# A change to a kernel

A Trainium2 kernel in Tile for eight cores. Each change is traced through the code before it is run; then its result is given, and at the end why.

## The inputs

From the reference program:

~~~python
kernel_name = 'mk_adj_resnorm_d2_adj_256_182b1b'
~~~

The reference program's inputs, by name, type and shape, before any split over the cores:

~~~text
x: bfloat16 [3327, 256]
adj: bfloat16 [3327, 3327]
L0_gnn_gat_W: bfloat16 [3, 256, 256]
L0_gnn_gat_a: bfloat16 [3, 512, 1]
L0_gnn_edge_Wih: bfloat16 [768, 256]
L0_gnn_edge_Whh: bfloat16 [768, 256]
L0_gnn_edge_bih: bfloat16 [768]
L0_gnn_edge_bhh: bfloat16 [768]
L0_gnn_node_Wih: bfloat16 [768, 256]
L0_gnn_node_Whh: bfloat16 [768, 256]
L0_gnn_node_bih: bfloat16 [768]
L0_gnn_node_bhh: bfloat16 [768]
L1_gnn_W: bfloat16 [4, 256, 64]
L1_gnn_a: bfloat16 [4, 128, 1]
~~~

## The kernel

This version passes the check below. Lines that stand in the diff are not repeated here, as marked.

~~~python
from contextlib import ExitStack
import numpy as np
import ml_dtypes
import concourse.bass as bass
import concourse.tile as tile
from concourse import mybir
from concourse.masks import make_identity
BF = mybir.dt.bfloat16
F32 = mybir.dt.float32
# ... lines 10 to 16 stand in the diff
B0 = -5.0
MAGIC = 12582912.0
def input_shard_spec():
    return {}
def bc(ap, shape):
    return ap.to_broadcast(shape)
def kernel(tc, ins, outs):
    nc = tc.nc
    V, S, G, T, SY = nc.vector, nc.scalar, nc.gpsimd, nc.tensor, nc.sync
    out = outs[0]
    adj, x_in = ins["adj"], ins["x"]
    pid = nc.partition_id()
    row0 = pid * NI
    tri = np.zeros((96, 480), np.float32)
    for h in range(3):
        for k2 in range(NB):
            for k in range(NB):
                w = max(k2 - k, 0)
                for g in range(4):
                    tri[h * NB + k2, h * 128 + g * NB + k] = w
                tri[h * NB + k2, 384 + h * NB + k] = w
    sel = np.zeros((96, 4), np.float32)
    sel2 = np.zeros((3, 384), np.float32)
    for h in range(3):
        sel[h * NB:(h + 1) * NB, h] = 1.0
        sel2[h, h * 128:(h + 1) * 128] = 1.0
    iot = np.broadcast_to(np.arange(NB, dtype=np.float32) + B0, (128, NB))
    c_tri = nc.inline_tensor(tri.astype(ml_dtypes.bfloat16), name="c_tri")
    c_sel = nc.inline_tensor(sel, name="c_sel")
    c_sel2 = nc.inline_tensor(sel2, name="c_sel2")
    c_iot = nc.inline_tensor(np.ascontiguousarray(iot).astype(ml_dtypes.bfloat16), name="c_iot")
    with ExitStack() as es_:
        sb = es_.enter_context(tc.sbuf_pool(name="sb", bufs=1))
        x1_ = ExitStack()
        p1 = x1_.enter_context(tc.sbuf_pool(name="p1", bufs=1))
        ident = sb.tile([128, 128], BF, name="ident")
        make_identity(nc, ident[:])
# ... lines 54 to 116 stand in the diff
        junk = p1.tile([128, D], F32, name="junk")
        for b in range(2):
            for w_ in range(2):
                for h in range(3):
                    V.tensor_tensor_reduce(out=junk[:], in0=W0[:, b, h, :], in1=a0[:, h, w_ * 256:(w_ + 1) * 256],
                                           scale=1.0, scalar=0.0, op0=ALU.mult, op1=ALU.add,
                                           accum_out=wa[:, b, w_ * 3 + h:w_ * 3 + h + 1])
        was = p1.tile([128, 2, 18], BF, name="was")
        wr = p1.tile([128, 2, 6], F32, name="wr")
        V.tensor_copy(was[:, :, 0:6], wa[:])
        V.tensor_tensor(out=wr[:], in0=wa[:], in1=was[:, :, 0:6], op=ALU.subtract)
        V.tensor_copy(was[:, :, 6:12], wr[:])
        V.tensor_tensor(out=wr[:], in0=wr[:], in1=was[:, :, 6:12], op=ALU.subtract)
        V.tensor_copy(was[:, :, 12:18], wr[:])
        xT = sb.tile([128, 2, NI], BF, name="xT")
        AT = sb.tile([128, NJ, NI], BF, name="AT")
        P = sb.tile([128, NJ, NI], BF, name="P")
        Z = sb.tile([128, NJ, NI], BF, name="Z")
        dbc = sb.tile([128, NI], BF, name="dbc")
        pzm = p1.tile([128, 4, 40], BF, name="pzm")
        PZ = p1.tile([128, NJ, 40], BF, name="PZ")
        E = sb.tile([128, NJ, 6], F32, name="E")
        em = sb.tile([128, 4, 6], F32, name="em")
        negc = sb.tile([128, 4], F32, name="negc")
        nsT = sb.tile([128, 2, NI], BF, name="nsT")
# ... lines 142 to 157 stand in the diff
            V.tensor_copy(us[:], up[:])
            V.tensor_tensor(out=u[:], in0=us[:, :, 0:6], in1=us[:, :, 6:12], op=ALU.add)
            V.tensor_tensor(out=u[:], in0=u[:], in1=us[:, :, 12:18], op=ALU.add)
            V.tensor_tensor(out=vv[:, :, 0, 0:3], in0=u[:, :, 0:3], in1=u[:, :, 3:6], op=ALU.subtract)
            V.tensor_tensor(out=vv[:, :, 0, 3:6], in0=u[:, :, 3:6], in1=u[:, :, 0:3], op=ALU.subtract)
            V.tensor_copy(vv[:, :, 1, 0:3], u[:, :, 3:6])
            V.tensor_copy(vv[:, :, 1, 3:6], u[:, :, 0:3])
            pz4 = pzm[:].rearrange("p t (w c) -> p t w c", w=2)
            V.memset(pzm[:], 0.0)
            V.memset(pz4[:, :, 0, 18:19], -1.0)
            V.memset(pz4[:, :, 1, 18:19], 1.0)
            for s_ in range(3):
                V.tensor_copy(pz4[:, :, :, 6 * s_:6 * s_ + 6], vv[:])
                if s_ < 2:
                    V.tensor_tensor(out=vv[:], in0=vv[:], in1=pz4[:, :, :, 6 * s_:6 * s_ + 6], op=ALU.subtract)
# ... lines 173 to 209 stand in the diff
            V.tensor_tensor(out=em[:], in0=es[:, :, 0:6], in1=es[:, :, 6:12], op=ALU.add)
            V.tensor_tensor(out=em[:], in0=em[:], in1=es[:, :, 12:18], op=ALU.add)
            V.tensor_copy(negc[:], es[:, :, 18])
            V.scalar_tensor_tensor(out=em[:], in0=em[:], scalar=0.2, in1=em[:], op0=ALU.mult, op1=ALU.max)
            gather(E, em, 6)
            nsp = [ps.tile([128, NI], F32, name=f"nsp{b}", tag=f"nsp{b}") for b in range(2)]
            for jt in range(NJ):
                for b in range(2):
                    T.matmul(nsp[b][:], lhsT=x[:, jt, b * 128:(b + 1) * 128], rhs=AT[:, jt, :], start=(jt == 0), stop=(jt == NJ - 1))
            for b in range(2):
                S.copy(nsT[:, b, :], nsp[b][:])
            for m in range(4):
                for b in range(2):
                    wp = ps.tile([128, 768], BF, name="wp", tag="tp", bufs=2)
                    for c in range(6):
                        T.transpose(wp[:, c * 128:(c + 1) * 128], WG[m][:, c, b * 128:(b + 1) * 128], ident[:])
                    S.copy(wT[m][:, b, :], wp[:])
            bp = ps.tile([128, 24], BF, name="bp", tag="mm", bufs=2)
            T.transpose(bp[:], braw[:], ident[0:24, 0:24])
            V.tensor_copy(bT[:], bp[:])
        x1_.close()
        x2_ = ExitStack()
        p2 = x2_.enter_context(tc.sbuf_pool(name="p2", bufs=1, reuse_waits="tile"))
        brz = sb.tile([128, 2, 4], F32, name="brz")
        for m in range(2):
            V.tensor_tensor(out=brz[:, m, :], in0=bT[:, 12 * m:12 * m + 4], in1=bT[:, 12 * m + 6:12 * m + 10], op=ALU.add)
        V.tensor_scalar(out=brz[:], in0=brz[:], scalar1=0.5, scalar2=None, op0=ALU.mult)
        wraw = p2.tile([128, 2, 264], BF, name="wraw")
        wext = sb.tile([128, 2, 265], BF, name="wext")
        wl = p2.tile([128, 2, 8], F32, name="wl")
        junk = p2.tile([128, 64], F32, name="junk2")
        for b in range(2):
            V.tensor_copy(wraw[:, b, 0:256], W1[:, b, :, :].rearrange("p h o -> p (h o)"))
            for w_ in range(2):
                for h in range(4):
                    V.tensor_tensor_reduce(out=junk[:, 0:64], in0=W1[:, b, h, :], in1=a1[:, h, 64 * w_:64 * w_ + 64],
                                           scale=1.0, scalar=0.0, op0=ALU.mult, op1=ALU.add,
                                           accum_out=wl[:, b, 4 * w_ + h:4 * w_ + h + 1])
        V.tensor_copy(wraw[:, :, 256:264], wl[:])
        onm = sb.tile([128, 128], BF, name="onm")
        V.memset(onm[:], 1.0 / 256)
        V.memset(wext[:, :, 264:265], 1.0 / 256)
        OHV = p2.tile([128, 3, 28, NB], BF, name="OHV")
        eqk = p2.tile([128, 3, NJ, NB], BF, name="eqk")
        OHS = p2.tile([128, NJ, 3 * NB], BF, name="OHS")
        OHT = [p2.tile([128, 7, 128], BF, name=f"OHT{h}") for h in range(3)]
        Th = [p2.tile([128, NI], BF, name=f"Th{h}") for h in range(3)]
        rdb = [p2.tile([128, NI], F32, name=f"rdb{h}") for h in range(3)]
        numT = p2.tile([128, 3, 2, NI], BF, name="numT")
        supT = p2.tile([128, 2, NI], BF, name="supT")
        yE = p2.tile([128, 2, NI], F32, name="yE")
        yT = sb.tile([128, 2, NI], BF, name="yT")
        def gru(ps, src, m, pre):
            wi, wh = wT[2 * m], wT[2 * m + 1]
            trz = p2.tile([128, 4, NI], BF, name=pre + "trz")
            nn = p2.tile([128, 2, NI], BF, name=pre + "nn")
            u1 = p2.tile([128, 2, NI], F32, name=pre + "u1")
            def mm(dst, w, rhs, c, st, sp):
                for b in range(2):
                    T.matmul(dst, lhsT=w[:, b, c * 128:(c + 1) * 128], rhs=rhs[:, b, :], start=st and b == 0, stop=sp and b == 1)
            for c in range(4):
                pp = ps.tile([128, NI], F32, name="gp", tag="gp", bufs=2)
                mm(pp[:], wh, xT, c, True, False)
                mm(pp[:], wi, src, c, False, True)
                S.activation(out=trz[:, c, :], in_=pp[:], func=AF.Tanh, scale=0.5, bias=brz[:, m, c:c + 1])
            for c in range(2):
                pg = ps.tile([128, NI], F32, name="gp", tag="gp", bufs=2)
                mm(pg[:], wh, xT, 4 + c, True, True)
                V.tensor_scalar(out=u1[:, c, :], in0=pg[:], scalar1=bT[:, 12 * m + 10 + c:12 * m + 11 + c], scalar2=0.5, op0=ALU.add, op1=ALU.mult)
                V.scalar_tensor_tensor(out=u1[:, c, :], in0=trz[:, c, :], scalar=1.0, in1=u1[:, c, :], op0=ALU.add, op1=ALU.mult)
                pi = ps.tile([128, NI], F32, name="gp", tag="gp", bufs=2)
                mm(pi[:], wi, src, 4 + c, True, True)
                V.tensor_tensor(out=u1[:, c, :], in0=u1[:, c, :], in1=pi[:], op=ALU.add)
                S.activation(out=nn[:, c, :], in_=u1[:, c, :], func=AF.Tanh, bias=bT[:, 12 * m + 4 + c:12 * m + 5 + c])
            w_ = p2.tile([128, 2, NI], BF, name=pre + "w")
            V.tensor_tensor(out=w_[:], in0=xT[:], in1=nn[:], op=ALU.subtract)
            V.scalar_tensor_tensor(out=w_[:], in0=trz[:, 2:4, :], scalar=1.0, in1=w_[:], op0=ALU.add, op1=ALU.mult)
            V.scalar_tensor_tensor(out=w_[:], in0=w_[:], scalar=0.5, in1=nn[:], op0=ALU.mult, op1=ALU.add)
            return w_
        kf = p2.tile([128, 3, NJ], F32, name="kf")
        ff = p2.tile([128, 3, NJ], F32, name="ff")
        kb = p2.tile([128, 3, NJ], BF, name="kb")
        vb = p2.tile([128, 3, NJ], BF, name="vb")
        Ep = E[:, :, 0:3].rearrange("p t c -> p c t")
        with tc.psum_pool(name="ps2", bufs=1) as ps:
            V.tensor_scalar(out=kf[:], in0=Ep, scalar1=1.0 / BW, scalar2=MAGIC, op0=ALU.mult, op1=ALU.add)
            V.tensor_scalar(out=kf[:], in0=kf[:], scalar1=MAGIC, scalar2=B0, op0=ALU.subtract, op1=ALU.max)
            V.tensor_scalar(out=kf[:], in0=kf[:], scalar1=B0 + NB - 1, scalar2=None, op0=ALU.min)
            V.tensor_copy(kb[:], kf[:])
            V.scalar_tensor_tensor(out=ff[:], in0=kf[:], scalar=-BW, in1=Ep, op0=ALU.mult, op1=ALU.add)
            V.tensor_scalar(out=ff[:], in0=ff[:], scalar1=BW / 2 + 0.5, scalar2=-BW / 2 - 0.5, op0=ALU.min, op1=ALU.max)
            S.activation(out=vb[:], in_=ff[:], func=AF.Exp)
            V.memset(OHV[:, :, 26:28, :], 0.0)
            for j0, j1 in ((0, 8), (8, 16), (16, 26)):
                n_ = j1 - j0
                sh = [128, 3, n_, NB]
                q_ = eqk[:, :, j0:j1, :]
                V.tensor_tensor(out=q_, in0=iota[:].unsqueeze(1).unsqueeze(1).to_broadcast(sh), in1=kb[:, :, j0:j1].unsqueeze(3).to_broadcast(sh), op=ALU.is_equal)
                v_ = vb[:, :, j0:j1].unsqueeze(3).to_broadcast(sh)
                V.tensor_tensor(out=OHS[:, j0:j1, :].rearrange("p t (h k) -> p h t k", h=3), in0=q_, in1=v_, op=ALU.mult)
                G.tensor_tensor(out=OHV[:, :, j0:j1, :], in0=q_, in1=v_, op=ALU.mult)
            sp = ps.tile([96, NI], F32, name="sp", tag="m0")
            for jt in range(NJ):
                T.matmul(sp[:], lhsT=OHS[:, jt, :], rhs=P[:, jt, :], start=(jt == 0), stop=(jt == NJ - 1))
            for h in range(3):
                op_ = ps.tile([128, 7, 128], BF, name="op_", tag="ph", bufs=2)
                for g in range(7):
                    T.transpose(op_[:, g, :], OHV[:, h, 4 * g:4 * g + 4, :].rearrange("p t k -> p (t k)"), ident[:])
                S.copy(OHT[h][:], op_[:])
            ind = p2.tile([96, NI], BF, name="ind")
            V.tensor_scalar(out=ind[:], in0=sp[:], scalar1=0.0, scalar2=None, op0=ALU.is_gt)
            for h in range(3):
                cp = ps.tile([128, NI], F32, name="cp", tag="gp", bufs=2)
                T.matmul(cp[:], lhsT=tri_s[:, h * 128:(h + 1) * 128], rhs=ind[:], start=True, stop=True)
                S.activation(out=Th[h][:], in_=cp[:], func=AF.Exp, scale=-BW)
            cp = ps.tile([128, NI], F32, name="cp", tag="gp", bufs=2)
            T.matmul(cp[0:96, :], lhsT=tri_s[:, 384:480], rhs=ind[:], start=True, stop=True)
            t96 = p2.tile([96, NI], F32, name="t96")
            S.activation(out=t96[:], in_=cp[0:96, :], func=AF.Exp, scale=-BW)
            V.tensor_tensor(out=t96[:], in0=t96[:], in1=sp[:], op=ALU.mult)
            dn = ps.tile([128, NI], F32, name="dn", tag="gp", bufs=2)
            T.matmul(dn[0:3, :], lhsT=sel_s[:, 0:3], rhs=t96[:], start=True, stop=True)
            rden = p2.tile([3, NI], F32, name="rden")
            V.tensor_scalar(out=rden[:], in0=dn[0:3, :], scalar1=1e-30, scalar2=3.0, op0=ALU.max, op1=ALU.mult)
            V.reciprocal(rden[:], rden[:])
            for h in range(3):
                rp = ps.tile([128, NI], F32, name="rp", tag="gp", bufs=2)
                T.matmul(rp[:], lhsT=sel2_s[:, h * 128:(h + 1) * 128], rhs=rden[:], start=True, stop=True)
                S.copy(rdb[h][:], rp[:])
            for h in range(3):
                npz = [ps.tile([128, NI], F32, name=f"np{b}", tag=f"m{b}") for b in range(2)]
                for k in range(13):
                    ph = ps.tile([128, 2, 512], F32, name="ph", tag="ph", bufs=2)
                    for q in range(2):
                        jt = 2 * k + q
                        g = 32 * (jt % 4)
                        T.matmul(ph[:, q, 0:NI], lhsT=OHT[h][g:g + 32, jt // 4, :], rhs=Th[h][g:g + 32, :], start=True, stop=True)
                    phs = p2.tile([128, 2, NI], BF, name="phs", tag="phs", bufs=3)
                    S.copy(phs[:], ph[:, :, 0:NI])
                    B = p2.tile([128, 2, NI], BF, name="B", tag="B", bufs=3)
                    V.tensor_tensor(out=B[:], in0=phs[:], in1=AT[:, 2 * k:2 * k + 2, :], op=ALU.mult)
                    for q in range(2):
                        jt = 2 * k + q
                        for b in range(2):
                            T.matmul(npz[b][:], lhsT=x[:, jt, b * 128:(b + 1) * 128], rhs=B[:, q, :], start=(jt == 0), stop=(jt == NJ - 1))
                for b in range(2):
                    V.tensor_tensor(out=numT[:, h, b, :], in0=npz[b][:], in1=rdb[h][:], op=ALU.mult)
            we = gru(ps, nsT, 0, "e")
            V.tensor_tensor(out=yE[:], in0=we[:], in1=dbc[:].unsqueeze(1).to_broadcast([128, 2, NI]), op=ALU.mult)
            V.tensor_tensor(out=yE[:], in0=yE[:], in1=xT[:], op=ALU.add)
            cw = ps.tile([128, 264], F32, name="cw", tag="gp", bufs=2)
            for b in range(2):
                T.matmul(cw[:], lhsT=onm[:], rhs=wraw[:, b, :], start=(b == 0), stop=(b == 1))
            for b in range(2):
                V.tensor_tensor(out=wext[:, b, 0:264], in0=wraw[:, b, :], in1=cw[:], op=ALU.subtract)
            for ob in range(2):
                su = ps.tile([128, NI], F32, name="su", tag="gp", bufs=2)
                for h in range(3):
                    for b in range(2):
                        T.matmul(su[:], lhsT=W0[:, b, h, ob * 128:(ob + 1) * 128], rhs=numT[:, h, b, :], start=(h == 0 and b == 0), stop=(h == 2 and b == 1))
                S.copy(supT[:, ob, :], su[:])
            wn = gru(ps, supT, 1, "n")
            yf = p2.tile([128, 2, NI], F32, name="yf")
            V.tensor_tensor(out=yf[:], in0=wn[:], in1=dbc[:].unsqueeze(1).to_broadcast([128, 2, NI]), op=ALU.mult)
# ... lines 374 to 379 stand in the diff
        PL = p3.tile([128, NJ, 268], BF, name="PL")
        gbc = p3.tile([128, 4, NI], BF, name="gbc")
# ... lines 382 to 411 stand in the diff
            V.tensor_scalar(out=sc[:], in0=sv[:], scalar1=60.0, scalar2=-60.0, op0=ALU.min, op1=ALU.max)
            dd = p3.tile([128, 4, 4], F32, name="dd")
            S.activation(out=dd[:], in_=sc[:, :, 4:8], func=AF.Exp, scale=0.2)
            gr = p3.tile([128, 4, 4], BF, name="gr")
            S.activation(out=gr[:], in_=sc[:, :, 0:4], func=AF.Exp, scale=-0.8)
            rr = p3.tile([128, 4, 4], F32, name="rr")
# ... lines 418 to 427 stand in the diff
            gather(PL, pl, 268)
# ... lines 429 to 442 stand in the diff
            S.activation(out=rall[:], in_=rall[:], func=AF.Exp, scale=0.8)
            acc = [ps.tile([128, 260], F32, name=f"acc{t}", tag=f"a{t}") for t in range(4)]
            for jt in range(NJ):
                M_ = p3.tile([128, 4, NI], BF, name="M_", tag="M_", bufs=3)
                for h in range(4):
# ... lines 448 to 477 stand in the diff
            [SY, S][r % 2].dma_start(out=out[r * NI:r * NI + 384, :].rearrange("(t p) d -> p t d", p=128), in_=OUT[:, 3 * r:3 * r + 3, :])
        ot4 = out[0:7 * NI, :].rearrange("(r c) d -> r c d", c=NI)
        S.dma_start(out=ot4[:, 384:400, :], in_=OUT[0:112, 24, :])
        S.dma_start(out=out[7 * NI + 384:7 * NI + 400, :], in_=OUT[112:128, 24, :])
        SY.dma_start(out=ot4[:, 400:416, :], in_=OUT[0:112, 25, :])
        SY.dma_start(out=out[7 * NI + 400:N, :], in_=OUT[112:127, 25, :])
~~~

## The check

Each version is built for the chip and then run in the instruction-level simulator with its race detector on. The run must end, and the outputs must be finite and agree with the reference within bounds. A version can fail by a data race, a semaphore race, a deadlock, NaN or inf, wrong values, a read of memory that it has not written, or a refusal by the build. The simulator fills memory that was never written with NaN and refuses most reads of bytes that still belong to an earlier tile. Tile gives a tile its slot at its first write; tiles of one tag take their slots in the order in which the code first writes them, while other ready work may be reordered; a deadlock over slots is found when the kernel is built.

## Change 1, to the kernel above

~~~diff
--- before.py
+++ after.py
@@ -10,7 +10,7 @@
 ALU = mybir.AluOpType
 AF = mybir.ActivationFunctionType
 N, D, NI, NJ = 3327, 256, 416, 26
-IT = [(0, 128), (128, 128), (256, 128), (384, 32)]
+IT = [0, 128, 256, 288]
 GROUPS = [list(range(8))]
 NB = 32
 BW = 72.0
@@ -54,63 +54,65 @@
         invid = sb.tile([128, 128], BF, name="invid")
         ones = p1.tile([128, 128], BF, name="ones")
         V.memset(ones[:], 1.0)
+        warm = p1.tile([128, NI], BF, name="warm")
+        V.memset(warm[:], 0.5)
         xl = p1.tile([128, 4, D], BF, name="xl")
-        V.memset(xl[:, 3, :], 0.0)
-        SY.dma_start(out=xl[:, 0:3, :], in_=x_in[bass.ds(row0, 384), :].rearrange("(t p) d -> p t d", p=128))
-        S.dma_start(out=xl[0:31, 3, :], in_=x_in[bass.ds(row0 + 384, 31), :])
+        A = p1.tile([128, 4, 3328], BF, name="A")
+        G.memset(xl[:, 3, :], 0.0)
+        G.memset(A[:, 3, :], 0.0)
+        G.memset(A[:, 0:3, 3327:3328], 0.0)
         last = (row0 + 415) % N
-        S.dma_start(out=xl[31:32, 3, :], in_=x_in[bass.ds(last, 1), :])
         W0 = sb.tile([128, 2, 3, D], BF, name="W0")
         a0 = p1.tile([128, 3, 512], BF, name="a0")
+        SY.dma_start(out=a0[:], in_=ins["L0_gnn_gat_a"].rearrange("h k o -> (h k o)").unsqueeze(0).to_broadcast([128, 1536]).rearrange("p (h k) -> p h k", h=3))
         for h in range(3):
             SY.dma_start(out=W0[:, :, h, :], in_=ins["L0_gnn_gat_W"][h].rearrange("(b p) o -> p b o", p=128))
-        S.dma_start(out=a0[:], in_=ins["L0_gnn_gat_a"].rearrange("h k o -> (h k o)").unsqueeze(0).to_broadcast([128, 1536]).rearrange("p (h k) -> p h k", h=3))
-        A = p1.tile([128, 4, 3328], BF, name="A")
-        V.memset(A[:, :, 3327:3328], 0.0)
+        SY.dma_start(out=xl[:, 0:3, :], in_=x_in[bass.ds(row0, 384), :].rearrange("(t p) d -> p t d", p=128))
+        SY.dma_start(out=xl[0:31, 3, :], in_=x_in[bass.ds(row0 + 384, 31), :])
+        SY.dma_start(out=xl[31:32, 3, :], in_=x_in[bass.ds(last, 1), :])
         for t in range(3):
-            [SY, S, SY][t].dma_start(out=A[:, t, 0:N], in_=adj[bass.ds(row0 + t * 128, 128), :])
-        S.dma_start(out=A[0:31, 3, 0:N], in_=adj[bass.ds(row0 + 384, 31), :])
-        S.dma_start(out=A[31:32, 3, 0:N], in_=adj[bass.ds(last, 1), :])
+            SY.dma_start(out=A[:, t, 0:N], in_=adj[bass.ds(row0 + t * 128, 128), :])
+        SY.dma_start(out=A[0:31, 3, 0:N], in_=adj[bass.ds(row0 + 384, 31), :])
+        SY.dma_start(out=A[31:32, 3, 0:N], in_=adj[bass.ds(last, 1), :])
         x = sb.tile([128, NJ, D], BF, name="x")
-        V.memset(x[96:128, 25, :], 0.0)
+        G.memset(x[96:128, 25, :], 0.0)
         for r in range(8):
             SY.dma_start(out=x[:, 3 * r:3 * r + 3, :], in_=x_in[r * NI:r * NI + 384, :].rearrange("(t p) d -> p t d", p=128))
         xt4 = x_in[0:7 * NI, :].rearrange("(r c) d -> r c d", c=NI)
-        S.dma_start(out=x[0:112, 24, :], in_=xt4[:, 384:400, :])
-        S.dma_start(out=x[112:128, 24, :], in_=x_in[7 * NI + 384:7 * NI + 400, :])
-        S.dma_start(out=x[0:112, 25, :], in_=xt4[:, 400:416, :])
-        S.dma_start(out=x[112:127, 25, :], in_=x_in[7 * NI + 400:N, :])
+        SY.dma_start(out=x[0:112, 24, :], in_=xt4[:, 384:400, :])
+        SY.dma_start(out=x[112:128, 24, :], in_=x_in[7 * NI + 384:7 * NI + 400, :])
+        SY.dma_start(out=x[0:112, 25, :], in_=xt4[:, 400:416, :])
+        SY.dma_start(out=x[112:127, 25, :], in_=x_in[7 * NI + 400:N, :])
+        iota = sb.tile([128, NB], BF, name="iota")
+        SY.dma_start(out=iota[:], in_=c_iot[:])
         tri_s = sb.tile([96, 480], BF, name="tri_s")
-        S.dma_start(out=tri_s[:], in_=c_tri[:])
-        sel_s = sb.tile([96, 4], F32, name="sel_s")
-        S.dma_start(out=sel_s[:], in_=c_sel[:])
-        sel2_s = sb.tile([3, 384], F32, name="sel2_s")
-        S.dma_start(out=sel2_s[:], in_=c_sel2[:])
-        iota = sb.tile([128, NB], BF, name="iota")
-        S.dma_start(out=iota[:], in_=c_iot[:])
+        SY.dma_start(out=tri_s[:], in_=c_tri[:])
         gn = ["L0_gnn_edge_Wih", "L0_gnn_edge_Whh", "L0_gnn_node_Wih", "L0_gnn_node_Whh"]
         gb = ["L0_gnn_edge_bih", "L0_gnn_edge_bhh", "L0_gnn_node_bih", "L0_gnn_node_bhh"]
         WG = []
+        braw = p1.tile([24, 128], BF, name="braw")
         for m, n_ in enumerate(gn):
             w = p1.tile([128, 6, D], BF, name=f"wg{m}")
             SY.dma_start(out=w[:], in_=ins[n_].rearrange("(c p) d -> p c d", p=128))
+            SY.dma_start(out=braw[6 * m:6 * m + 6, :], in_=ins[gb[m]].rearrange("(c p) -> c p", p=128))
             WG.append(w)
-        braw = p1.tile([24, 128], BF, name="braw")
-        for m, n_ in enumerate(gb):
-            S.dma_start(out=braw[6 * m:6 * m + 6, :], in_=ins[n_].rearrange("(c p) -> c p", p=128))
+        sel_s = sb.tile([96, 4], F32, name="sel_s")
+        SY.dma_start(out=sel_s[:], in_=c_sel[:])
+        sel2_s = sb.tile([3, 384], F32, name="sel2_s")
+        SY.dma_start(out=sel2_s[:], in_=c_sel2[:])
         W1 = sb.tile([128, 2, 4, 64], BF, name="W1")
         for h in range(4):
-            S.dma_start(out=W1[:, :, h, :], in_=ins["L1_gnn_W"][h].rearrange("(b p) o -> p b o", p=128))
+            SY.dma_start(out=W1[:, :, h, :], in_=ins["L1_gnn_W"][h].rearrange("(b p) o -> p b o", p=128))
         a1 = sb.tile([128, 4, 128], BF, name="a1")
-        S.dma_start(out=a1[:], in_=ins["L1_gnn_a"].rearrange("h k o -> (h k o)").unsqueeze(0).to_broadcast([128, 512]).rearrange("p (h k) -> p h k", h=4))
+        SY.dma_start(out=a1[:], in_=ins["L1_gnn_a"].rearrange("h k o -> (h k o)").unsqueeze(0).to_broadcast([128, 512]).rearrange("p (h k) -> p h k", h=4))
         def gather(dst, mine, fdim, pl=None):
             with tc.collective(replica_groups=GROUPS, shared_outs=[dst[:]], sems=1) as cc:
                 (r,) = cc.sems
                 tot = cc.remote_dma_broadcast_einops(
                     dst[:, 0:24, :].rearrange("p (r t) f -> p r (t f)", t=3),
                     mine[:, 0:3, :].rearrange("p t f -> p (t f)"), remote_sem=r, repeat="R p f -> S p R f")
-                tot += cc.remote_dma_broadcast_einops(dst[:, 24, :], mine[0:16, 3, :], remote_sem=r, repeat="R p f -> S (R p) f")
-                tot += cc.remote_dma_broadcast_einops(dst[:, 25, :], mine[16:32, 3, :], remote_sem=r, repeat="R p f -> S (R p) f")
+                tot += cc.remote_dma_broadcast_einops(dst[:, 24, :], mine[96:112, 3, :], remote_sem=r, repeat="R p f -> S (R p) f")
+                tot += cc.remote_dma_broadcast_einops(dst[:, 25, :], mine[112:128, 3, :], remote_sem=r, repeat="R p f -> S (R p) f")
                 cc.wait_inc(r, tot, acquire=[dst[:]])
         V.tensor_scalar(out=invid[:], in0=ident[:], scalar1=-1.0, scalar2=1.0, op0=ALU.mult, op1=ALU.add)
         wa = p1.tile([128, 2, 6], F32, name="wa")
@@ -142,16 +144,19 @@
         wT = [sb.tile([128, 2, 768], BF, name=f"wT{m}") for m in range(4)]
         bT = sb.tile([128, 24], F32, name="bT")
         with tc.psum_pool(name="ps1", bufs=1) as ps:
-            for t, (i0, n) in enumerate(IT):
-                tp = ps.tile([128, 2, NI], BF, name="tp", tag="tp", bufs=2)
-                for b in range(2):
-                    T.transpose(tp[:, b, 0:n], xl[0:n, t, b * 128:(b + 1) * 128], ident[0:n, 0:n])
-                S.copy(xT[:, :, i0:i0 + n], tp[:, :, 0:n])
+            wu = ps.tile([128, NI], F32, name="wu", tag="mm", bufs=2)
+            for _ in range(14):
+                T.matmul(wu[:], lhsT=warm[:, 0:128], rhs=warm[:], start=True, stop=True)
+            tp = ps.tile([128, 2, NI], BF, name="tp", tag="tp", bufs=2)
+            for t in range(4):
+                n = 128 if t < 3 else 32
+                for b in range(2):
+                    T.transpose(tp[:, b, 128 * t:128 * t + n], xl[:, t, b * 128:(b + 1) * 128], ident[:, 0:n])
+            S.copy(xT[:], tp[:])
             up = ps.tile([128, 4, 18], F32, name="up", tag="mm", bufs=2)
-            V.memset(up[:], 0.0)
-            for t, (i0, n) in enumerate(IT):
-                for b in range(2):
-                    T.matmul(up[0:n, t, :], lhsT=xT[:, b, i0:i0 + n], rhs=was[:, b, :], start=(b == 0), stop=(b == 1))
+            for t, i0 in enumerate(IT):
+                for b in range(2):
+                    T.matmul(up[:, t, :], lhsT=xT[:, b, i0:i0 + 128], rhs=was[:, b, :], start=(b == 0), stop=(b == 1))
             us = p1.tile([128, 4, 18], F32, name="us")
             u = p1.tile([128, 4, 6], F32, name="u")
             vv = p1.tile([128, 4, 2, 6], F32, name="vv")
@@ -173,37 +178,39 @@
             gather(PZ, pzm, 40)
             dg = p1.tile([128, 4, 128], BF, name="dg")
             dps = ps.tile([128, NI], F32, name="dps", tag="mm", bufs=2)
-            for t, (i0, n) in enumerate(IT):
+            G.memset(dg[:, 3, :], 0.0)
+            for t in range(4):
+                i0, n = 128 * t, (128 if t < 3 else 32)
                 blk = A[0:n, t, bass.ds(row0 + i0, n)]
                 V.tensor_tensor(out=dg[0:n, t, 0:n], in0=blk, in1=ident[0:n, 0:n], op=ALU.mult)
                 V.tensor_tensor(out=blk, in0=blk, in1=invid[0:n, 0:n], op=ALU.mult)
-                T.matmul(dps[:, i0:i0 + n], lhsT=ones[0:n, :], rhs=dg[0:n, t, 0:n], start=True, stop=True)
+                T.matmul(dps[:, i0:i0 + n], lhsT=ones[:], rhs=dg[:, t, 0:n], start=True, stop=True)
             S.copy(dbc[:], dps[:])
             Atl = p1.tile([128, 4, 2, 128], BF, name="Atl")
-            for t, (i0, n) in enumerate(IT):
-                V.tensor_copy(Atl[0:n, t, :, :].rearrange("p w (r c) -> p w r c", c=16),
-                              A[0:n, t, :].rearrange("p (r c) -> p r c", c=NI)[:, :, 384:416].rearrange("p r (w c) -> p w r c", w=2))
+            for t in range(4):
+                G.tensor_copy(Atl[:, t, :, :].rearrange("p w (r c) -> p w r c", c=16),
+                              A[:, t, :].rearrange("p (r c) -> p r c", c=NI)[:, :, 384:416].rearrange("p r (w c) -> p w r c", w=2))
             pzp = ps.tile([128, 4, 20], F32, name="pzp", tag="pzp")
-            V.memset(pzp[:], 0.0)
-            def acols(t, n, jt):
+            def acols(t, jt):
                 if jt < 24:
                     r, tt = divmod(jt, 3)
                     c = r * NI + tt * 128
-                    return A[0:n, t, c:c + 128]
-                return Atl[0:n, t, jt - 24, :]
+                    return A[:, t, c:c + 128]
+                return Atl[:, t, jt - 24, :]
             for k in range(13):
                 tp = ps.tile([128, 2, NI], BF, name="tp", tag="tp", bufs=2)
                 for q in range(2):
-                    for t, (i0, n) in enumerate(IT):
-                        T.transpose(tp[:, q, i0:i0 + n], acols(t, n, 2 * k + q), ident[0:n, 0:n])
+                    for t in range(4):
+                        n = 128 if t < 3 else 32
+                        T.transpose(tp[:, q, 128 * t:128 * t + n], acols(t, 2 * k + q), ident[:, 0:n])
                 js = slice(2 * k, 2 * k + 2)
                 S.copy(AT[:, js, :], tp[:])
                 V.tensor_scalar(out=P[:, js, :], in0=AT[:, js, :], scalar1=0.0, scalar2=None, op0=ALU.is_gt)
                 V.tensor_scalar(out=Z[:, js, :], in0=AT[:, js, :], scalar1=0.0, scalar2=None, op0=ALU.not_equal)
             for jt in range(NJ):
                 for w_, M_ in enumerate((P, Z)):
-                    for t, (i0, n) in enumerate(IT):
-                        T.matmul(pzp[0:n, t, 0:19], lhsT=M_[:, jt, i0:i0 + n], rhs=PZ[:, jt, 20 * w_:20 * w_ + 19],
+                    for t, i0 in enumerate(IT):
+                        T.matmul(pzp[:, t, 0:19], lhsT=M_[:, jt, i0:i0 + 128], rhs=PZ[:, jt, 20 * w_:20 * w_ + 19],
                                  start=(jt == 0 and w_ == 0 and t == 0), stop=(jt == NJ - 1 and w_ == 1), skip_group_check=True)
             es = p1.tile([128, 4, 20], F32, name="es")
             V.tensor_copy(es[:], pzp[:])
@@ -374,6 +381,8 @@
             V.tensor_tensor(out=yT[:], in0=yf[:], in1=yE[:], op=ALU.add)
         x2_.close()
         p3 = es_.enter_context(tc.sbuf_pool(name="p3", bufs=1, reuse_waits="tile"))
+        mhalf = p3.tile([128, 4], F32, name="mhalf")
+        V.memset(mhalf[:], -0.5)
         sq = p3.tile([128, 2, NI], BF, name="sq")
         V.tensor_tensor(out=sq[:], in0=yT[:], in1=yT[:], op=ALU.mult)
         pl = p3.tile([128, 4, 268], BF, name="pl")
@@ -382,30 +391,25 @@
         x1 = p3.tile([128, 4, D], F32, name="x1")
         selfw = p3.tile([128, 4, 4], F32, name="selfw")
         om = p3.tile([128, 4, D], BF, name="om")
-        V.memset(om[:], 0.0)
-        V.memset(pl[:], 0.0)
         sraw = p3.tile([128, 4, 9], F32, name="sraw")
-        V.memset(sraw[:], 0.0)
         ex2 = p3.tile([128, 4], F32, name="ex2")
-        V.memset(ex2[:], 1.0)
         with tc.psum_pool(name="ps3", bufs=1) as ps:
             whp = [ps.tile([128, 265], F32, name=f"whp{t}", tag=f"a{t}") for t in range(4)]
             exp_ = ps.tile([128, 4], F32, name="exp_", tag="m", bufs=1)
-            for t, (i0, n) in enumerate(IT):
-                for b in range(2):
-                    T.matmul(whp[t][0:n, :], lhsT=yT[:, b, i0:i0 + n], rhs=wext[:, b, :], start=(b == 0), stop=(b == 1))
-                for b in range(2):
-                    T.matmul(exp_[0:n, t:t + 1], lhsT=sq[:, b, i0:i0 + n], rhs=onm[:, 0:1], start=(b == 0), stop=(b == 1))
-                V.tensor_copy(sraw[0:n, t, :], whp[t][0:n, 256:265])
-                V.tensor_copy(ex2[0:n, t:t + 1], exp_[0:n, t:t + 1])
+            for t, i0 in enumerate(IT):
+                for b in range(2):
+                    T.matmul(whp[t][:, :], lhsT=yT[:, b, i0:i0 + 128], rhs=wext[:, b, :], start=(b == 0), stop=(b == 1))
+                for b in range(2):
+                    T.matmul(exp_[:, t:t + 1], lhsT=sq[:, b, i0:i0 + 128], rhs=onm[:, 0:1], start=(b == 0), stop=(b == 1))
+                V.tensor_copy(sraw[:, t, :], whp[t][:, 256:265])
+                V.tensor_copy(ex2[:, t:t + 1], exp_[:, t:t + 1])
             mean = sraw[:, :, 8]
             rstd = p3.tile([128, 4], F32, name="rstd")
             tmp = p3.tile([128, 4], F32, name="tmp")
             V.tensor_tensor(out=tmp[:], in0=mean, in1=mean, op=ALU.mult)
             V.tensor_tensor(out=tmp[:], in0=ex2[:], in1=tmp[:], op=ALU.subtract)
             V.tensor_scalar(out=tmp[:], in0=tmp[:], scalar1=0.0, scalar2=1e-5, op0=ALU.max, op1=ALU.add)
-            S.activation(out=rstd[:], in_=tmp[:], func=AF.Ln)
-            S.activation(out=rstd[:], in_=rstd[:], func=AF.Exp, scale=-0.5)
+            G.tensor_tensor(out=rstd[:], in0=tmp[:], in1=mhalf[:], op=ALU.pow)
             sv = p3.tile([128, 4, 8], F32, name="sv")
             V.tensor_tensor(out=sv[:], in0=sraw[:, :, 0:8], in1=rstd[:].unsqueeze(2).to_broadcast([128, 4, 8]), op=ALU.mult)
             sc = p3.tile([128, 4, 8], F32, name="sc")
@@ -418,10 +422,10 @@
             S.activation(out=rr[:], in_=sc[:, :, 4:8], func=AF.Exp, scale=0.8)
             scl = p3.tile([128, 4, 4], F32, name="scl")
             V.tensor_tensor(out=scl[:], in0=dd[:], in1=rstd[:].unsqueeze(2).to_broadcast([128, 4, 4]), op=ALU.mult)
-            for t, (i0, n) in enumerate(IT):
-                V.tensor_tensor(out=pl[0:n, t, 0:260].rearrange("p (h o) -> p h o", o=65)[:, :, 0:64],
-                                in0=whp[t][0:n, 0:256].rearrange("p (h o) -> p h o", o=64),
-                                in1=scl[0:n, t, :].unsqueeze(2).to_broadcast([n, 4, 64]), op=ALU.mult)
+            for t, i0 in enumerate(IT):
+                V.tensor_tensor(out=pl[:, t, 0:260].rearrange("p (h o) -> p h o", o=65)[:, :, 0:64],
+                                in0=whp[t][:, 0:256].rearrange("p (h o) -> p h o", o=64),
+                                in1=scl[:, t, :].unsqueeze(2).to_broadcast([128, 4, 64]), op=ALU.mult)
             V.tensor_copy(pl[:, :, 0:260].rearrange("p t (h o) -> p t h o", o=65)[:, :, :, 64], dd[:])
             V.tensor_copy(pl[:, :, 260:264], sv[:, :, 4:8])
             V.tensor_tensor(out=pl[:, :, 264:268], in0=sv[:, :, 4:8], in1=pl[:, :, 260:264], op=ALU.subtract)
@@ -429,14 +433,15 @@
             V.tensor_tensor(out=selfw[:], in0=gr[:], in1=rr[:], op=ALU.max)
             for h in range(4):
                 gp = ps.tile([128, NI], F32, name="gp", tag="m2", bufs=2)
-                for t, (i0, n) in enumerate(IT):
-                    T.matmul(gp[:, i0:i0 + n], lhsT=gr[0:n, t, h:h + 1].to_broadcast([n, 128]), rhs=ident[0:n, 0:n], start=True, stop=True)
+                for t in range(4):
+                    o0, n = (128 * t, 128) if t < 3 else (384, 32)
+                    T.matmul(gp[:, o0:o0 + n], lhsT=gr[:, t, h:h + 1].to_broadcast([128, 128]), rhs=ident[:, 128 - n:128], start=True, stop=True)
                 S.copy(gbc[:, h, :], gp[:])
-            for t, (i0, n) in enumerate(IT):
+            for t, i0 in enumerate(IT):
                 xp = ps.tile([128, D], BF, name="xp", tag="m2", bufs=2)
                 for b in range(2):
-                    T.transpose(xp[0:n, b * 128:(b + 1) * 128], yT[:, b, i0:i0 + n], ident[:])
-                V.tensor_scalar(out=x1[0:n, t, :], in0=xp[0:n, :], scalar1=sraw[0:n, t, 8:9], scalar2=rstd[0:n, t:t + 1], op0=ALU.subtract, op1=ALU.mult)
+                    T.transpose(xp[:, b * 128:(b + 1) * 128], yT[:, b, i0:i0 + 128], ident[:])
+                V.tensor_scalar(out=x1[:, t, :], in0=xp[:, :], scalar1=sraw[:, t, 8:9], scalar2=rstd[:, t:t + 1], op0=ALU.subtract, op1=ALU.mult)
             rall = p3.tile([128, NJ, 4], F32, name="rall")
             V.tensor_tensor(out=rall[:], in0=PL[:, :, 260:264], in1=PL[:, :, 264:268], op=ALU.add)
             V.tensor_scalar(out=rall[:], in0=rall[:], scalar1=60.0, scalar2=-60.0, op0=ALU.min, op1=ALU.max)
@@ -448,30 +453,30 @@
                     V.tensor_scalar(out=M_[:, h, :], in0=gbc[:, h, :], scalar1=rall[:, jt, h:h + 1], scalar2=None, op0=ALU.max)
                 B1 = p3.tile([128, 4, NI], BF, name="B1", tag="B1", bufs=3)
                 V.tensor_tensor(out=B1[:], in0=M_[:], in1=Z[:, jt, :].unsqueeze(1).to_broadcast([128, 4, NI]), op=ALU.mult)
-                for t, (i0, n) in enumerate(IT):
+                for t, i0 in enumerate(IT):
                     for h in range(4):
-                        T.matmul(acc[t][0:n, 65 * h:65 * h + 65], lhsT=B1[:, h, i0:i0 + n], rhs=PL[:, jt, 65 * h:65 * h + 65],
+                        T.matmul(acc[t][:, 65 * h:65 * h + 65], lhsT=B1[:, h, i0:i0 + 128], rhs=PL[:, jt, 65 * h:65 * h + 65],
                                  start=(jt == 0 and h == 0), stop=(jt == NJ - 1), skip_group_check=True)
-            for t, (i0, n) in enumerate(IT):
+            for t, i0 in enumerate(IT):
                 st = p3.tile([128, 4, 65], F32, name="st", tag="st", bufs=2)
-                V.tensor_tensor(out=st[0:n], in0=pl[0:n, t, 0:260].rearrange("p (h o) -> p h o", o=65),
-                                in1=selfw[0:n, t, :].unsqueeze(2).to_broadcast([n, 4, 65]), op=ALU.mult)
-                V.tensor_tensor(out=st[0:n], in0=st[0:n], in1=acc[t][0:n, :].rearrange("p (h o) -> p h o", o=65), op=ALU.add)
+                V.tensor_tensor(out=st[:], in0=pl[:, t, 0:260].rearrange("p (h o) -> p h o", o=65),
+                                in1=selfw[:, t, :].unsqueeze(2).to_broadcast([128, 4, 65]), op=ALU.mult)
+                V.tensor_tensor(out=st[:], in0=st[:], in1=acc[t][:, :].rearrange("p (h o) -> p h o", o=65), op=ALU.add)
                 rc = p3.tile([128, 4], F32, name="rc", tag="rc", bufs=2)
-                V.reciprocal(rc[0:n], st[0:n, :, 64])
+                V.reciprocal(rc[:], st[:, :, 64])
                 z = p3.tile([128, 4, 64], F32, name="z", tag="z", bufs=2)
-                V.tensor_tensor(out=z[0:n], in0=st[0:n, :, 0:64], in1=rc[0:n].unsqueeze(2).to_broadcast([n, 4, 64]), op=ALU.mult)
-                zz = z[0:n].rearrange("p h o -> p (h o)")
-                V.tensor_tensor(out=zz, in0=zz, in1=x1[0:n, t, :], op=ALU.add)
+                V.tensor_tensor(out=z[:], in0=st[:, :, 0:64], in1=rc[:].unsqueeze(2).to_broadcast([128, 4, 64]), op=ALU.mult)
+                zz = z[:].rearrange("p h o -> p (h o)")
+                V.tensor_tensor(out=zz, in0=zz, in1=x1[:, t, :], op=ALU.add)
                 bs = p3.tile([128, 6], F32, name="bs", tag="bs", bufs=2)
                 ba = p3.tile([128, 2], F32, name="ba", tag="ba", bufs=2)
-                V.bn_stats(bs[0:n], zz)
-                V.bn_aggr(ba[0:n], bs[0:n])
+                V.bn_stats(bs[:], zz)
+                V.bn_aggr(ba[:], bs[:])
                 rs = p3.tile([128, 1], F32, name="rs", tag="rs", bufs=2)
-                V.tensor_scalar(out=rs[0:n], in0=ba[0:n, 1:2], scalar1=1e-5, scalar2=None, op0=ALU.add)
-                S.activation(out=rs[0:n], in_=rs[0:n], func=AF.Ln)
-                S.activation(out=rs[0:n], in_=rs[0:n], func=AF.Exp, scale=-0.5)
-                V.tensor_scalar(out=om[0:n, t, :], in0=zz, scalar1=ba[0:n, 0:1], scalar2=rs[0:n], op0=ALU.subtract, op1=ALU.mult)
+                V.tensor_scalar(out=rs[:], in0=ba[:, 1:2], scalar1=1e-5, scalar2=None, op0=ALU.add)
+                S.activation(out=rs[:], in_=rs[:], func=AF.Ln)
+                S.activation(out=rs[:], in_=rs[:], func=AF.Exp, scale=-0.5)
+                V.tensor_scalar(out=om[:, t, :], in0=zz, scalar1=ba[:, 0:1], scalar2=rs[:], op0=ALU.subtract, op1=ALU.mult)
         OUT = p3.tile([128, NJ, D], BF, name="OUT")
         gather(OUT, om, D)
         for r in range(8):
~~~

### Trace

1. Hunks in order.
 - `IT` becomes four window starts, 0, 128, 256 and 288.
 - Loads: nearly all move to SY. New `warm`; `xl[:, 3]`, `A[:, 3]` and column 3327 are zeroed on G. Constants and `braw` are reordered.
 - `gather`: tail sources move to partitions 96:112 and 112:128.
 - ps1 start: `wu` is added in tag `mm`, `xT` uses one `tp`, `up` is full height without its memset.
 - ps1 middle: `dg`, `Atl` and `acols` are full height; `V.memset(pzp[:], 0.0)` is removed; the pzp matmuls are full height.
 - p3: `mhalf` is added, and the memsets of `om`, `pl`, `sraw` and `ex2` are removed. whp, exp_, gp, xp, acc and the epilogue are full height; rstd uses pow on G.

2. Tail mapping. Window t=3 covers local items 288..415, so partitions 96..127 hold items 384..415. The old layout had them at 0..31. `gather` now sends `mine[96:112, 3, :]` (384..399) to column 24 and `mine[112:128, 3, :]` (400..415) to column 25, as before. pzm, em, pl and om are all built in this layout. Items 288..383 appear in both t=2 and t=3, but the gather takes the t=2 copy plus only the last 32 rows of t=3. The mapping is consistent.

3. Is `xl` written wherever it is read? `xl[:, 3, :]` is zeroed, then rows 0:31 and 31:32 are loaded; slots 0:3 are loaded over 128 partitions. The transpose for t=3 reads all 128 rows of `xl` against `ident[:, 0:32]`. The product in.T @ identity has shape [128, 32] and picks rows 0..31, into `tp[:, b, 384:416]`. Together with 0:384, all 416 columns are written before `S.copy(xT[:], tp[:])`. The identity is not square here. As a matmul, K=128, M=128, N=32 is sound; the Trainium skill does not say whether the builder demands a square one. Some build risk stays.

4. PSUM space in ps1: tp 2, mm 2, pzp 1, nsp0 and nsp1 2, which is 7 banks of 8. `wu` is 1664 bytes, one bank, written 14 times and never read. Tag mm order is wu, up, dps, bp over two slots. dps needs the slot of wu, whose last access is a matmul with no dependence on dps. No cycle forms. `warm` adds only 832 bytes of SBUF per partition.

5. `up` without its memset: each t runs b=0 with start and b=1 without, in sequence. Each start clears the bank's bits but leaves earlier data. The tile is [128, 4, 18] and each matmul writes all 18 columns, N of `was[:, b, :]`. Every element that `V.tensor_copy(us[:], up[:])` reads is written.

6. `A`: slots 0..2 get columns 0..3326 by DMA and column 3327 by memset; slot 3 is zeroed, then rows 0..31 are loaded. `Atl` reads all rows, all defined. The diagonal block at t=3 uses `i0 = 384`, n=32, ending at 2912+416 = 3328 on core 7, in bounds. `dg[:, 3, :]` is zeroed on G before V writes 0:32, and dg[:, 0:3] is written over 128 rows. `dps` covers 0:416. This part closes with `G.memset(dg[:, 3, :], 0.0)`.

7. `pzp` without its memset. It is `ps.tile([128, 4, 20], F32, ...)`. Its only writers are now `T.matmul(pzp[:, t, 0:19], ... rhs=PZ[:, jt, 20 * w_:20 * w_ + 19], ...)`. First trip: jt=0, w_=0, t=0 starts and clears the bits of the bank on all four quadrants. t=1..3 find clear bits and overwrite. Middle trip jt=13 adds; the last, jt=25, adds. Accumulation over columns 0..18 is right. Who writes column 19? For t=0..3 the written columns are 0..18, 20..38, 40..58, 60..78 of 80. Columns 19, 39, 59 and 79 have no writer.

8. Is column 19 read? `es = p1.tile([128, 4, 20], F32, name="es")` is followed by `V.tensor_copy(es[:], pzp[:])`, which reads all 20. Before the change, `V.memset(pzp[:], 0.0)` filled column 19. Now four words per partition are read with no write. pzp has its own tag and bank in the first PSUM pool, so those bytes were never written by anyone and hold the NaN fill. A matmul's start clears bits, not data, so it supplies nothing.

9. Does the NaN travel? Later reads of `es` are 0:6, 6:12, 12:18 and 18; none takes column 19. The output values would stay finite. The fault is the read itself, which the check names. The rest of the code also guards such words: `V.memset(OHV[:, :, 26:28, :], 0.0)` fills blocks whose transposed rows in `OHT` no head matmul ever uses.

10. p3 part. whp writes all 265 columns on 128 rows, so `sraw` 0:9 and `ex2` 0:4 are fully written. `pl` gets 64 of each 65 columns, the 65th from dd, then 260:264 and 264:268, so nothing is left open. `om` is written over four full slots. acc has 4*65 = 260 columns, with one start per bank at h=0 and disjoint columns after.

11. `gp` at t=3: rhs is `ident[:, 96:128]`, which selects gr partitions 96..127, items 384..415, into columns 384:416. That is correct. pow on G reads SBUF tiles `tmp` and `mhalf`, with tmp at least 1e-5 and exponent -0.5, giving a finite rstd. No PSUM operand reaches G.

12. Weighing. The read in step 8 happens on every schedule, in the first PSUM phase. The earlier risk is a builder refusal of the rectangular transpose identity, only possible. A race is unlikely, since the tiles' accesses are tracked. The main doubt is that the NaN is dead data, so a check looking only at live values would let it through; a report could also call it a NaN met on the way. The forecast is that the run stops on the copy of never-written `pzp` words.

Verdict before the run: it reads memory that it has not written, or goes out of bounds (chance of passing: 24 in 100).

### Result

The version read memory that it had not written, or went out of bounds.

~~~text
concourse.bass_interp.WorkerFailure: Worker process crashed during simulation: 1 (exit code 1), 2 (exit code 1), 3 (exit code 1), 4 (exit code 1), 5 (exit code 1), 6 (exit code 1), 7 (exit code 1), 8 (exit code 1)
Worker 1 raised RuntimeError: Attempt to read data for psum tensor pzp_299 (id: 5) accessed memory that's partially uninitialized
(The other workers' errors are in this exception's `raised`, and on stderr.)
~~~

## Trying a fix

Steps 7 and 8 found this fault. The message's `pzp` is the `[128, 4, 20]` tile whose columns 19 lost their only writer with `V.memset(pzp[:], 0.0)`; the copy into `es` reads them. Only columns 0:19 are used, so narrowing the copy suffices and keeps the memset out.

~~~diff
--- before.py
+++ after.py
@@ -214,5 +214,5 @@
                                  start=(jt == 0 and w_ == 0 and t == 0), stop=(jt == NJ - 1 and w_ == 1), skip_group_check=True)
             es = p1.tile([128, 4, 20], F32, name="es")
-            V.tensor_copy(es[:], pzp[:])
+            V.tensor_copy(es[:, :, 0:19], pzp[:, :, 0:19])
             V.tensor_tensor(out=em[:], in0=es[:, :, 0:6], in1=es[:, :, 6:12], op=ALU.add)
             V.tensor_tensor(out=em[:], in0=em[:], in1=es[:, :, 12:18], op=ALU.add)
~~~

The copy now reads exactly the 19 columns per window that the matmuls write on all 128 partitions. Later reads of `es` stop at column 18, so its unwritten column 19 stays unread. No space is added. The run was already past the build and the rectangular transposes of `xl`. What remains is what the first fault hid: the shifted tail in the later gathers, `ALU.pow` on G and the full-height epilogue. Their counts and writes agree, so a pass is likely. Chance of passing: 88 in 100.

The patched version passed the check.

The pass confirms that the copy of column 19 was the fault met, and that nothing it hid fails the check; the patched version was not run on a chip. The patch cures the fault: the unwritten words are no longer read. It adds no order and gives up no part of the change. Zeroing `pzp` again would also mend it, at the price of the removed memset. No hunk of the change was tested alone.

## Why change 1 failed

The rule is the check's: the simulator refuses most reads of memory never written, this copy's included, whether or not the value is used later. As the PSUM page of the Trainium skill states, a matmul's start clears written-bits over the bank and supplies no data outside its own output. Before the change, `V.memset(pzp[:], 0.0)` protected the same copy.

On a chip (not run), the PSUM page says data persists from the previous kernel. The copy would carry stale words into a column that nothing reads, so only the checker objects.

The trace in hindsight. The forecast was right. Step 8 decided it, resting on the column count of step 7: 4 × 19 = 76 of 80 columns written, four left open. Step 9 correctly found column 19 dead downstream, and the result settles step 12's doubt: the check stops at the read itself, live or not. Step 3's doubt over `ident[:, 0:32]` in a transpose rested on unknown builder behaviour; the build went through, since the simulation ran, and the patched version keeps that form and passes. The last sentence of step 6 misplaces `G.memset(dg[:, 3, :], 0.0)`: it does not close that part but stands before the loop that writes and reads `dg`. Nothing in the verdict rests on it.

To carry over. When a memset of a tile is removed, compare the partitions and columns that the remaining writers fill with those that each later read covers. Padding that is read counts too, and in PSUM a matmul's start flag does not fill it: it clears bits and writes no data outside the matmul's output.
